# A change to a kernel

A Trainium2 kernel in raw Bass for eight cores. Each change is traced through the code before it is run; then its result is given, and at the end why.

## The inputs

From the reference program:

~~~python
kernel_name = 'mk_flamingo_gated_d1_seqx_r8_f29c62'
~~~

The reference program's inputs, by name, type and shape, before any split over the cores:

~~~text
x: float32 [16, 128, 128]
ctx_1024: float32 [16, 77, 128]
g_xattn: float32 [1]
g_ffn: float32 [1]
L0_xattn_Wq: float32 [128, 128]
L0_xattn_Wkv: float32 [128, 256]
L0_xattn_Wproj: float32 [128, 128]
L0_xattn_q_gamma: float32 [8]
L0_xattn_k_gamma: float32 [8]
L0_ffn_Wg: float32 [128, 8]
L0_ffn_bg: float32 [8]
L0_ffn_W1: float32 [8, 128, 512]
L0_ffn_b1: float32 [8, 512]
L0_ffn_W3: float32 [8, 128, 512]
L0_ffn_b3: float32 [8, 512]
L0_ffn_W2: float32 [8, 512, 128]
L0_ffn_b2: float32 [8, 128]
~~~

## The kernel

This version passes the check below.

~~~python
import numpy as np
import concourse.bass as bass
from concourse import mybir
from concourse.alu_op_type import AluOpType as ALU
from contextlib import ExitStack
CORES = 8
BATCHES = 16
NB = BATCHES // CORES
P = 128
D = 128
T = NB * P
HEADS = 16
HD = D // HEADS
KEYS = 77
KP = KEYS + 1
FF = 512
EXPERTS = 8
FB = FF // P
UNITS = EXPERTS * FB
EW = 3 * FF
SLOT = 32
ROWG = P // SLOT
BLK = HEADS // ROWG
VPITCH = SLOT + HD
NK = NB * KEYS
LN_EPS, RMS_EPS, TOP_EPS = 1e-5, 1e-6, 1e-6
PAIRS = UNITS // 2
EP = FB // 2
LAG = 3
FFB = 4
NCH = 2
A_COLS = dict(wq=D, wkv=2 * D, ctxT=NB * KP, xT=T)
B_COLS = dict(ident=P, gq=HD, gk=HD, bg=EXPERTS, iota=EXPERTS, sel_e=EXPERTS, wg=EXPERTS, b1=UNITS, b3=UNITS,
              b2=D, wp=D)
def places(cols):
    at, start = {}, 0
    for name, width in cols.items():
        at[name] = slice(start, start + width)
        start += width
    return at, start
A_AT, A_W = places(A_COLS)
B_AT, B_W = places(B_COLS)
KV_AT, XT_AT, WP_AT = A_AT["wkv"].start, A_AT["xT"].start, B_AT["wp"].start
ON_VECTOR = (1, 2)
EARLY = 3
WARM = dict(start=10, norm=4, large=4, ln=4, var=3, x2=6)
FIRST_STEPS, STEPS = 5, 3
ADDED = (6, 7, 9, 11, 13)
def piece(k):
    return slice(k * FF, (k + 1) * FF)
def build(nc, in_a, in_b, in_g, in_w, out):
    f32, f32r, u32 = mybir.dt.float32, mybir.dt.float32r, mybir.dt.uint32
    ACT, AX = mybir.ActivationFunctionType, mybir.AxisListType
    with ExitStack() as stack:
        def sb(name, shape, dt=f32):
            return stack.enter_context(nc.sbuf_tensor(name, shape, dt))
        def sem(name):
            return stack.enter_context(nc.semaphore(name))
        a_sb, b_sb = sb("a_sb", [P, A_W]), sb("b_sb", [P, WP_AT])
        xT, wq, wkv = (a_sb[:, A_AT[n]] for n in ("xT", "wq", "wkv"))
        ctxT = a_sb[:, A_AT["ctxT"]].rearrange("p (b t) -> p b t", b=NB)[:, :, 0:KEYS]
        ident, iota, gq, gk = (b_sb[:, B_AT[n]] for n in ("ident", "iota", "gq", "gk"))
        bg, wg = (b_sb[:, B_AT[n]] for n in ("bg", "wg"))
        wp_sb = sb("wp_sb", [P, D])
        wp = wp_sb[:, :]
        b1, b3 = (b_sb[:, B_AT[n]] for n in ("b1", "b3"))
        b2_twice = b_sb[0:2 * EXPERTS, B_AT["b2"]]
        sel_e_raw = b_sb[0:2 * EXPERTS, B_AT["sel_e"]]
        gates = sb("gates", [P, 2])
        w_raw = sb("w_raw", [P, EXPERTS, EW])
        w_hi, w_lo = sb("w_hi", [P, EXPERTS, 2 * FF], f32r), sb("w_lo", [P, EXPERTS, 2 * FF], f32r)
        sel_e = sb("sel_e", [2 * EXPERTS, EXPERTS], f32r)
        mean_w, eps_w = sb("mean_w", [P, P]), sb("eps_w", [P, P])
        center, head_w = sb("center", [P, P]), sb("head_w", [P, P])
        filler = sb("filler", [P, 2 * P], f32r)
        of_head, of_row, of_dim = sb("of_head", [P, HEADS]), sb("of_row", [P, BLK]), sb("of_dim", [P, HD])
        pick = sb("pick", [P, BLK], f32r)
        gam, gcol = sb("gam", [P, HD]), sb("gcol", [P, 1])
        wc, pad = sb("wc", [P, D]), sb("pad", [P, 1])
        bias_q, bias_k, bias_x = sb("bias_q", [P, 1]), sb("bias_k", [P, 1]), sb("bias_x", [P, 1])
        ksq, kln, ky, kt, ku, kg, kn = (sb(n, [P, NK]) for n in ("ksq", "kln", "ky", "kt", "ku", "kg", "kn"))
        xsq, qsq, qln, qy, qt, qu, qg, qS = (
            sb(n, [P, NB, P]) for n in ("xsq", "qsq", "qln", "qy", "qt", "qu", "qg", "qS"))
        kbd = sb("kbd", [P, NB, BLK, KEYS])
        m_t, mS = sb("m_t", [P, NB, P]), sb("mS", [P, NB, P], f32r)
        va, ones = sb("va", [KEYS, NB, ROWG, BLK * VPITCH]), sb("ones", [KEYS, BLK * VPITCH])
        probs = sb("probs", [KEYS, NB, ROWG, BLK * P])
        rden, oT = sb("rden", [P, NB, P]), sb("oT", [P, NB, P])
        wpg, wpc, wsum, wmean = sb("wpg", [P, D]), sb("wpc", [P, D]), sb("wsum", [P, 1]), sb("wmean", [P, 1])
        csq, cln, cy, ct, cu, cg = (sb(n, [P, NB, P]) for n in ("csq", "cln", "cy", "ct", "cu", "cg"))
        x2 = sb("x2", [P, NB, P])
        x2h, x2l = sb("x2h", [P, T], f32r), sb("x2l", [P, T], f32r)
        lg, ex, pr = (sb(n, [P, NB, EXPERTS]) for n in ("lg", "ex", "pr"))
        r4, s4 = sb("r4", [P, NB]), sb("s4", [P, NB])
        top, topi, topf = sb("top", [P, NB, 8]), sb("topi", [P, NB, 8], u32), sb("topf", [P, NB, 2])
        e12, cw = sb("e12", [P, NB, 2, EXPERTS]), sb("cw", [P, NB, EXPERTS])
        c_st = sb("c_st", [P, NB, 2 * EXPERTS], f32r)
        cT = sb("cT", [2 * EXPERTS, T], f32r)
        cbc = sb("cbc", [P, EXPERTS // 2, 2 * T])
        hf = sb("hf", [P, FFB, 2 * T])
        yt, acc = sb("yt", [P, 2, T]), sb("acc", [P, T])
        bank = [stack.enter_context(nc.psum_tensor(f"bank{i}", [P, 512], f32)) for i in range(8)]
        cm_ps, xc_ps, q_ps, k_ps = bank[0][:, 0:D], bank[7][:, 0:T], [bank[1][:, 0:P], bank[2][:, 0:P]], bank[3][:, 0:NK]
        msq_ps, msk_ps, v_ps = [bank[4][:, 0:P], bank[5][:, 0:P]], bank[6][:, 0:NK], bank[0][0:KEYS, 0:T]
        max_ps = [[bank[3], bank[6], bank[4], bank[7]], [bank[5], bank[3], bank[6], bank[5]]]
        mT_ps = bank[0][:, 0:P]
        score = [[bank[1], bank[2], bank[4], bank[7]], [bank[5], bank[3], bank[6], bank[0]]]
        o_ps = [bank[1][:, 0:P], bank[4][:, 0:P]]
        den_ps = [bank[1][:, P:2 * P], bank[2][:, 0:P]]
        c_ps, var_ps = [bank[7][:, 0:P], bank[5][:, 0:P]], [bank[1][:, 0:P], bank[3][:, 0:P]]
        x1_ps = bank[6][:, 0:T]
        lg_ps = bank[2][:, 0:NB * EXPERTS]
        cT_ps, base_ps = bank[3][0:2 * EXPERTS, 0:T], bank[3][:, 0:T]
        cbc_ps = [bank[2], bank[3]]
        up = [(bank[0], bank[1])[(t - (t > 2)) % 2] for t in range(PAIRS)]
        gate = [(bank[4], bank[5])[(t - (t > 2)) % 2] for t in range(PAIRS)]
        up[2], gate[2], up[PAIRS - 1], gate[PAIRS - 1] = bank[3], bank[7], bank[2], bank[3]
        y_ps = [bank[6 + e % 2][:, 0:T] for e in range(EXPERTS - 1)] + [up[PAIRS - 3][:, 0:T]]
        wq_in, kv_in, xT_in, id_in, b_in, wp_in, g_in, out_done = (
            sem(n) for n in ("wq_in", "kv_in", "xT_in", "id_in", "b_in", "wp_in", "g_in", "out_done"))
        w_in = [sem(f"w_in{e}") for e in range(EXPERTS)]
        hi_done = [sem(f"hi_done{e}") for e in range(EXPERTS)]
        lo_done = [sem(f"lo_done{e}") for e in range(EXPERTS)]
        init, pool_init, center_done, head_done, row_done, pick_done, sel_done, tanh_done = (
            sem(n) for n in ("init", "pool_init", "center_done", "head_done", "row_done", "pick_done", "sel_done",
                             "tanh_done"))
        dve_step = sem("dve_step")
        cm_full, wc_done, k_full, xc_full, q_full, v_full = (
            sem(n) for n in ("cm_full", "wc_done", "k_full", "xc_full", "q_full", "v_full"))
        ksq_done, xsq_done, qsq_done, v_done = (sem(n) for n in ("ksq_done", "xsq_done", "qsq_done", "v_done"))
        msk_full, msq_full = sem("msk_full"), sem("msq_full")
        kln_done, ky_done, kt_done, kg_done, ku_done, kn_done, kbd_done = (
            sem(n) for n in ("kln_done", "ky_done", "kt_done", "kg_done", "ku_done", "kn_done", "kbd_done"))
        kbd1_done = sem("kbd1_done")
        qln_done, qy_done, qt_done, qg_done, qu_done, qS_done = (
            sem(n) for n in ("qln_done", "qy_done", "qt_done", "qg_done", "qu_done", "qS_done"))
        max_full, max_done, mT_full = sem("max_full"), sem("max_done"), sem("mT_full")
        mS_done = [sem(f"mS_done{b}") for b in range(NB)]
        score_full, probs_done = sem("score_full"), sem("probs_done")
        den_full, o_full, rden_done, oT_done = (sem(n) for n in ("den_full", "o_full", "rden_done", "oT_done"))
        wpg_done, wpc_done = sem("wpg_done"), sem("wpc_done")
        c_full, csq_done, var_full, x1_full, x1_done = (
            sem(n) for n in ("c_full", "csq_done", "var_full", "x1_full", "x1_done"))
        cln_done, cy_done, ct_done, cg_done, cu_done, x2_done = (
            sem(n) for n in ("cln_done", "cy_done", "ct_done", "cg_done", "cu_done", "x2_done"))
        x2h_done, x2l_done, lg_full, lg_done, ex_done, route_step = (
            sem(n) for n in ("x2h_done", "x2l_done", "lg_full", "lg_done", "ex_done", "route_step"))
        cT_full, cT_done, base_full = (sem(n) for n in ("cT_full", "cT_done", "base_full"))
        up_full, gate_full, silu_done, h_done, down_done = (
            sem(n) for n in ("up_full", "gate_full", "silu_done", "h_done", "down_done"))
        cbc_full, cbc_done, y_read, acc_done, out_ready = (
            sem(n) for n in ("cbc_full", "cbc_done", "y_read", "acc_done", "out_ready"))
        ROUTED = 14
        block = stack.enter_context(nc.Block())
        def nth(b, j):
            return b * ROWG + j
        def rows(r):
            return slice(SLOT * r, SLOT * (r + 1))
        def cols(i):
            return slice(P * i, P * (i + 1))
        def before(t):
            return t - 3 if t in (3, 4) else t - 2
        @block.sync
        def _(sp):
            sp.dma_start(a_sb[:, 0:KV_AT], in_a[:, 0:KV_AT]).then_inc(wq_in, 16)
            sp.dma_start(a_sb[:, KV_AT:XT_AT], in_a[:, KV_AT:XT_AT]).then_inc(kv_in, 16)
            sp.dma_start(a_sb[:, XT_AT:A_W], in_a[:, XT_AT:A_W]).then_inc(xT_in, 16)
            for e in range(EXPERTS):
                sp.dma_start(w_raw[:, e, :], in_w[e, :, :]).then_inc(w_in[e], 16)
            sp.wait_ge(out_ready, NB)
            sp.dma_start(out, acc[:, :]).then_inc(out_done, 16)
            sp.wait_ge(out_done, 16)
        @block.gpsimd
        def _(pool):
            def split_lo(e, k):
                pool.wait_ge(hi_done[e], k + 1)
                s = piece(k)
                nc.gpsimd.tensor_tensor(w_lo[:, e, s], w_raw[:, e, s], w_hi[:, e, s].bitcast(f32),
                                        ALU.subtract).then_inc(lo_done[e], 1)
            nc.gpsimd.memset(m_t[:, :, :], 0.0).then_inc(pool_init, 1)
            nc.gpsimd.memset(va[:, :, :, :], 0.0).then_inc(pool_init, 1)
            nc.gpsimd.memset(ones[:, :], 0.0).then_inc(pool_init, 1)
            pool.wait_ge(pool_init, 3)
            nc.gpsimd.memset(ones[:, :].rearrange("p (i s) -> p i s", i=BLK)[:, :, 0:HD], 1.0).then_inc(pool_init, 1)
            pool.wait_ge(kn_done, 1)
            pool.wait_ge(row_done, 1)
            nc.gpsimd.tensor_tensor(kbd[:, 1, :, :], kn[:, KEYS:NK].unsqueeze(1).to_broadcast([P, BLK, KEYS]),
                                    of_row[:, :].unsqueeze(2).to_broadcast([P, BLK, KEYS]), ALU.mult).then_inc(kbd1_done, 1)
            for e in range(EXPERTS):
                if e == EARLY:
                    pool.wait_ge(x2l_done, NB)
                for k in range(NCH):
                    split_lo(e, k)
        @block.scalar
        def _(act):
            act.dma_start(b_sb[:, 0:P], in_b[:, 0:P]).then_inc(id_in, 16)
            act.dma_start(b_sb[:, P:WP_AT], in_b[:, P:WP_AT]).then_inc(b_in, 16)
            act.dma_start(gates[:, :], in_g).then_inc(g_in, 16)
            nc.scalar.preload_act_table_set("natural_log_exp_and_others")
            for i in range(BLK):
                act.dma_start(wp_sb[rows(i), :], in_b[:, WP_AT:B_W].rearrange("(r i d) c -> i r d c", r=ROWG, i=BLK)[i]
                              ).then_inc(wp_in, 16)
            def split_hi(e, k):
                act.wait_ge(w_in[e], 16)
                s = piece(k)
                nc.scalar.copy(w_hi[:, e, s], w_raw[:, e, s]).then_inc(hi_done[e], 1)
            act.wait_ge(k_full, 1)
            nc.scalar.activation(ksq[:, :], k_ps, ACT.Square).then_inc(ksq_done, 1)
            act.wait_ge(xc_full, 1)
            nc.scalar.activation(xsq[:, :, :].rearrange("p b t -> p (b t)"), xc_ps, ACT.Square).then_inc(xsq_done, 1)
            for b in range(NB):
                act.wait_ge(q_full, b + 1)
                nc.scalar.activation(qsq[:, b, :], q_ps[b], ACT.Square).then_inc(qsq_done, 1)
            act.wait_ge(init, 3)
            act.wait_ge(msk_full, 1)
            nc.scalar.activation(kln[:, :], msk_ps, ACT.Ln, bias=bias_k[:, 0:1]).then_inc(kln_done, 1)
            act.wait_ge(kln_done, 1)
            nc.scalar.activation(ky[:, :], kln[:, :], ACT.Exp, scale=-0.5).then_inc(ky_done, 1)
            act.wait_ge(ky_done, 1)
            nc.scalar.activation(kt[:, :], ky[:, :], ACT.Square).then_inc(kt_done, 1)
            for b in range(NB):
                act.wait_ge(msq_full, b + 1)
                nc.scalar.activation(qln[:, b, :], msq_ps[b], ACT.Ln, bias=bias_q[:, 0:1]).then_inc(qln_done, 1)
                act.wait_ge(qln_done, b + 1)
                nc.scalar.activation(qy[:, b, :], qln[:, b, :], ACT.Exp, scale=-0.5).then_inc(qy_done, 1)
                act.wait_ge(qy_done, b + 1)
                nc.scalar.activation(qt[:, b, :], qy[:, b, :], ACT.Square).then_inc(qt_done, 1)
            act.wait_ge(pool_init, 3)
            act.wait_ge(v_full, 1)
            for b in range(NB):
                nc.scalar.copy(va[:, b, :, :].rearrange("p i (r s) -> p r i s", r=ROWG)[:, :, :, 0:HD],
                               v_ps[:, cols(b)].rearrange("p (r i d) -> p r i d", r=ROWG, i=BLK)).then_inc(v_done, 1)
            nc.scalar.preload_act_table_set("exp_and_others")
            act.wait_ge(g_in, 16)
            nc.scalar.activation(gates[:, :], gates[:, :], ACT.Tanh).then_inc(tanh_done, 1)
            act.wait_ge(b_in, 16)
            nc.scalar.copy(sel_e[:, :], sel_e_raw).then_inc(sel_done, 1)
            for k in range(NCH):
                split_hi(0, k)
            act.wait_ge(mT_full, 1)
            nc.scalar.copy(mS[:, 0, :], mT_ps).then_inc(mS_done[0], 1)
            for b in range(NB):
                act.wait_ge(score_full, ROWG * (b + 1))
                for r in range(ROWG):
                    nc.scalar.activation(probs[:, b, r, :], score[b][r][0:KEYS, :], ACT.Exp).then_inc(probs_done, 1)
            def square(b):
                act.wait_ge(c_full, b + 1)
                nc.scalar.activation(csq[:, b, :], c_ps[b], ACT.Square).then_inc(csq_done, 1)
            def root(b):
                act.wait_ge(var_full, b + 1)
                nc.scalar.activation(cln[:, b, :], var_ps[b], ACT.Ln, bias=bias_x[:, 0:1]).then_inc(cln_done, 1)
                act.wait_ge(cln_done, b + 1)
                nc.scalar.activation(cy[:, b, :], cln[:, b, :], ACT.Exp, scale=-0.5).then_inc(cy_done, 1)
                act.wait_ge(cy_done, b + 1)
                nc.scalar.activation(ct[:, b, :], cy[:, b, :], ACT.Square).then_inc(ct_done, 1)
            def x2_high(b):
                act.wait_ge(x2_done, b + 1)
                nc.scalar.copy(x2h[:, cols(b)], x2[:, b, :]).then_inc(x2h_done, 1)
            square(0)
            nc.scalar.preload_act_table_set("natural_log_exp_and_others")
            root(0)
            square(1)
            x2_high(0)
            root(1)
            x2_high(1)
            act.wait_ge(lg_done, 1)
            nc.scalar.activation(ex[:, :, :], lg[:, :, :], ACT.Exp).then_inc(ex_done, 1)
            nc.scalar.preload_act_table_set("silu_and_others")
            def silu(t):
                act.wait_ge(up_full, t + 1)
                if t >= FFB:
                    act.wait_ge(down_done, t - FFB + 1)
                for k in range(2):
                    nc.scalar.activation(hf[:, t % FFB, k * T:(k + 1) * T], up[t][:, k * T:(k + 1) * T], ACT.Silu,
                                         bias=b1[:, 2 * t + k:2 * t + k + 1]).then_inc(silu_done, 1)
            def broadcast(g):
                act.wait_ge(cbc_full, g + 1)
                nc.scalar.copy(cbc[:, g, :], cbc_ps[g % 2][:, :]).then_inc(cbc_done, 1)
            late = [(e, k) for e in range(EARLY, EXPERTS) for k in range(NCH)]
            for t in range(PAIRS):
                silu(t)
                if t == 4:
                    act.wait_ge(cT_full, 1)
                    nc.scalar.copy(cT[:, :], cT_ps).then_inc(cT_done, 1)
                if 5 <= t < 5 + EXPERTS // 2:
                    broadcast(t - 5)
                if late:
                    split_hi(*late.pop(0))
        @block.vector
        def _(dve):
            ve = nc.vector
            steps = [0]
            def link(ins):
                steps[0] += 1
                ins.then_inc(dve_step, 1)
                dve.wait_ge(dve_step, steps[0])
            def hold():
                return ve.memset(pad[:, :], 0.0)
            ve.memset(filler[:, :].bitcast(f32), 1.0).then_inc(init, 1)
            ve.memset(mean_w[:, :], 1.0 / D).then_inc(init, 1)
            ve.memset(eps_w[:, :], RMS_EPS / D)
            ve.memset(bias_q[:, :], RMS_EPS * LN_EPS)
            ve.memset(bias_x[:, :], LN_EPS)
            ve.memset(bias_k[:, :], RMS_EPS).then_inc(init, 1)
            dve.wait_ge(id_in, 16)
            ve.tensor_scalar(center[:, :], ident, 1.0 / D, None, ALU.subtract).then_inc(center_done, 1)
            dve.wait_ge(cm_full, 1)
            ve.tensor_tensor(wc[:, :], wq, cm_ps, ALU.subtract).then_inc(wc_done, 1)
            link(ve.tensor_reduce(of_head[:, :], ident.rearrange("p (h d) -> p h d", d=HD), AX.X, ALU.add))
            ve.tensor_scalar(head_w[:, :].rearrange("p (h d) -> p h d", d=HD),
                             of_head[:, :].unsqueeze(2).to_broadcast([P, HEADS, HD]), 1.0 / HD, None,
                             ALU.mult).then_inc(head_done, 1)
            ve.tensor_reduce(of_row[:, :], of_head[:, :].rearrange("p (r i) -> p i r", i=BLK), AX.X,
                             ALU.add).then_inc(row_done, 1)
            ve.tensor_reduce(pick[:, :], ident.rearrange("p (r s) -> p s r", r=ROWG)[:, 0:BLK, :], AX.X,
                             ALU.max).then_inc(pick_done, 1)
            ve.tensor_reduce(of_dim[:, :], ident.rearrange("p (h d) -> p d h", d=HD), AX.X, ALU.add)
            dve.wait_ge(b_in, 16)
            link(ve.scalar_tensor_tensor(out=gam[:, :], in0=gk, scalar=-0.5 * float(HD) ** -0.5, in1=gq,
                                         op0=ALU.mult, op1=ALU.mult))
            link(ve.tensor_tensor(gam[:, :], gam[:, :], of_dim[:, :], ALU.mult))
            link(ve.tensor_reduce(gcol[:, :], gam[:, :], AX.X, ALU.add))
            dve.wait_ge(ky_done, 1)
            ve.scalar_tensor_tensor(out=kg[:, :], in0=k_ps, scalar=gcol[:, 0:1], in1=ky[:, :],
                                    op0=ALU.mult, op1=ALU.mult).then_inc(kg_done, 1)
            dve.wait_ge(kt_done, 1)
            ve.scalar_tensor_tensor(out=ku[:, :], in0=msk_ps, scalar=RMS_EPS, in1=kt[:, :],
                                    op0=ALU.add, op1=ALU.mult).then_inc(ku_done, 1)
            dve.wait_ge(ku_done, 1)
            ve.scalar_tensor_tensor(out=kn[:, :], in0=ku[:, :], scalar=-3.0, in1=kg[:, :],
                                    op0=ALU.add, op1=ALU.mult).then_inc(kn_done, 1)
            dve.wait_ge(kn_done, 1)
            ve.tensor_tensor(kbd[:, 0, :, :], kn[:, 0:KEYS].unsqueeze(1).to_broadcast([P, BLK, KEYS]),
                             of_row[:, :].unsqueeze(2).to_broadcast([P, BLK, KEYS]), ALU.mult).then_inc(kbd_done, 1)
            for b in range(NB):
                dve.wait_ge(qy_done, b + 1)
                ve.scalar_tensor_tensor(out=qg[:, b, :], in0=q_ps[b], scalar=-0.5, in1=qy[:, b, :],
                                        op0=ALU.mult, op1=ALU.mult).then_inc(qg_done, 1)
                dve.wait_ge(qt_done, b + 1)
                ve.scalar_tensor_tensor(out=qu[:, b, :], in0=msq_ps[b], scalar=RMS_EPS * LN_EPS, in1=qt[:, b, :],
                                        op0=ALU.add, op1=ALU.mult).then_inc(qu_done, 1)
                dve.wait_ge(qu_done, b + 1)
                ve.scalar_tensor_tensor(out=qS[:, b, :], in0=qu[:, b, :], scalar=-3.0, in1=qg[:, b, :],
                                        op0=ALU.add, op1=ALU.mult).then_inc(qS_done, 1)
            dve.wait_ge(pool_init, 1)
            for b in range(NB):
                for r in range(ROWG):
                    dve.wait_ge(max_full, nth(b, r) + 1)
                    ve.tensor_reduce(m_t[:, b, SLOT * r:SLOT * r + BLK],
                                     max_ps[b][r][:, 0:BLK * KEYS].rearrange("p (i t) -> p i t", i=BLK),
                                     AX.X, ALU.max, negate=True).then_inc(max_done, 1)
            dve.wait_ge(mT_full, 2)
            ve.tensor_copy(mS[:, 1, :], mT_ps).then_inc(mS_done[1], 1)
            for e in ON_VECTOR:
                dve.wait_ge(w_in[e], 16)
                for k in range(NCH):
                    ve.tensor_copy(w_hi[:, e, piece(k)], w_raw[:, e, piece(k)]).then_inc(hi_done[e], 1)
            dve.wait_ge(tanh_done, 1)
            dve.wait_ge(wp_in, 16 * BLK)
            ve.tensor_scalar(wpg[:, :], wp, gates[:, 0:1], None, ALU.mult).then_inc(wpg_done, 1)
            dve.wait_ge(wpg_done, 1)
            link(ve.tensor_reduce(wsum[:, :], wpg[:, :], AX.X, ALU.add))
            link(ve.tensor_scalar(wmean[:, :], wsum[:, :], 1.0 / D, None, ALU.mult))
            ve.tensor_scalar(wpc[:, :], wpg[:, :], wmean[:, 0:1], None, ALU.subtract).then_inc(wpc_done, 1)
            for b in range(NB):
                dve.wait_ge(den_full, b + 1)
                if b == 0:
                    dve.wait_ge(o_full, 1)
                ve.reciprocal(rden[:, b, :], den_ps[b]).then_inc(rden_done, 1)
                dve.wait_ge(rden_done, b + 1)
                dve.wait_ge(o_full, b + 1)
                ve.tensor_tensor(oT[:, b, :], o_ps[b], rden[:, b, :], ALU.mult).then_inc(oT_done, 1)
            def normed(b):
                dve.wait_ge(cy_done, b + 1)
                ve.scalar_tensor_tensor(out=cg[:, b, :], in0=c_ps[b], scalar=-0.5, in1=cy[:, b, :],
                                        op0=ALU.mult, op1=ALU.mult).then_inc(cg_done, 1)
                dve.wait_ge(ct_done, b + 1)
                ve.scalar_tensor_tensor(out=cu[:, b, :], in0=var_ps[b], scalar=LN_EPS, in1=ct[:, b, :],
                                        op0=ALU.add, op1=ALU.mult).then_inc(cu_done, 1)
                dve.wait_ge(cu_done, b + 1)
                dve.wait_ge(cg_done, b + 1)
                ve.scalar_tensor_tensor(out=x2[:, b, :], in0=cu[:, b, :], scalar=-3.0, in1=cg[:, b, :],
                                        op0=ALU.add, op1=ALU.mult).then_inc(x2_done, 1)
            def x2_low(b):
                dve.wait_ge(x2h_done, b + 1)
                ve.tensor_tensor(x2l[:, cols(b)], x2[:, b, :], x2h[:, cols(b)].bitcast(f32),
                                 ALU.subtract).then_inc(x2l_done, 1)
            normed(0)
            x2_low(0)
            normed(1)
            x2_low(1)
            dve.wait_ge(lg_full, NB)
            link(ve.tensor_tensor(lg[:, :, :], lg_ps.rearrange("p (b e) -> p b e", b=NB),
                                  bg.unsqueeze(1).to_broadcast([P, NB, EXPERTS]), ALU.add))
            link(ve.tensor_reduce(r4[:, :], lg[:, :, :], AX.X, ALU.max))
            ve.tensor_tensor(lg[:, :, :], lg[:, :, :], r4[:, :].unsqueeze(2).to_broadcast([P, NB, EXPERTS]),
                             ALU.subtract).then_inc(lg_done, 1)
            dve.wait_ge(x1_full, 1)
            ve.tensor_copy(acc[:, :], x1_ps).then_inc(x1_done, 1)
            routed = [0]
            def route(ins):
                routed[0] += 1
                ins.then_inc(route_step, 1)
            def wide(ap, n):
                return ap.unsqueeze(2).to_broadcast([P, NB, n])
            def each_batch(op):
                hold()
                for b in range(NB):
                    ins = op(b)
                return ins
            def after_exp():
                dve.wait_ge(ex_done, 1)
                return ve.tensor_reduce(s4[:, :], ex[:, :, :], AX.X, ALU.add)
            pairs = [P, NB, 2, EXPERTS]
            router = [
                after_exp,
                lambda: ve.reciprocal(r4[:, :], s4[:, :]),
                lambda: ve.tensor_tensor(pr[:, :, :], ex[:, :, :], wide(r4[:, :], EXPERTS), ALU.mult),
                lambda: each_batch(lambda b: ve.max(top[:, b, :], pr[:, b, :])),
                lambda: each_batch(lambda b: ve.max_index(topi[:, b, :], top[:, b, :], pr[:, b, :])),
                lambda: ve.tensor_copy(topf[:, :, :], topi[:, :, 0:2]),
                lambda: ve.scalar_tensor_tensor(out=s4[:, :], in0=top[:, :, 0], scalar=TOP_EPS, in1=top[:, :, 1],
                                                op0=ALU.add, op1=ALU.add),
                lambda: ve.reciprocal(r4[:, :], s4[:, :]),
                lambda: ve.scalar_tensor_tensor(out=top[:, :, 0:2], in0=top[:, :, 0:2], scalar=gates[:, 1:2],
                                                in1=wide(r4[:, :], 2), op0=ALU.mult, op1=ALU.mult),
                lambda: ve.tensor_tensor(e12[:, :, :, :], iota.unsqueeze(1).unsqueeze(1).to_broadcast(pairs),
                                         topf[:, :, :].unsqueeze(3).to_broadcast(pairs), ALU.is_equal),
                lambda: ve.tensor_tensor(e12[:, :, :, :], e12[:, :, :, :],
                                         top[:, :, 0:2].unsqueeze(3).to_broadcast(pairs), ALU.mult),
                lambda: ve.tensor_tensor(cw[:, :, :], e12[:, :, 0, :], e12[:, :, 1, :], ALU.add),
                lambda: ve.tensor_copy(c_st[:, :, 0:EXPERTS], cw[:, :, :]),
                lambda: ve.tensor_tensor(c_st[:, :, EXPERTS:2 * EXPERTS], cw[:, :, :],
                                         c_st[:, :, 0:EXPERTS].bitcast(f32), ALU.subtract),
            ]
            assert ROUTED == len(router)
            def router_steps(n):
                for _ in range(min(n, len(router))):
                    if routed[0]:
                        dve.wait_ge(route_step, routed[0])
                    route(router.pop(0)())
            def hidden(t):
                dve.wait_ge(gate_full, t + 1)
                for k in range(2):
                    dve.wait_ge(silu_done, 2 * t + k + 1)
                    s = slice(k * T, (k + 1) * T)
                    ve.scalar_tensor_tensor(out=hf[:, t % FFB, s], in0=gate[t][:, s],
                                            scalar=b3[:, 2 * t + k:2 * t + k + 1], in1=hf[:, t % FFB, s],
                                            op0=ALU.add, op1=ALU.mult).then_inc(h_done, 1)
                router_steps(STEPS)
            def weigh_last():
                dve.wait_ge(down_done, PAIRS)
                dve.wait_ge(acc_done, EXPERTS - 1)
                last, halves = (EXPERTS - 1) % 2, [cols(b) for b in range(NB)]
                for s in halves:
                    ve.tensor_tensor(yt[:, last, s], y_ps[-1][:, s], cbc[:, EXPERTS // 2 - 1, T:2 * T][:, s],
                                     ALU.mult).then_inc(y_read, 1)
                dve.wait_ge(acc_done, EXPERTS)
                for b, s in enumerate(halves):
                    dve.wait_ge(y_read, EXPERTS + b)
                    ve.tensor_tensor(acc[:, s], acc[:, s], yt[:, last, s], ALU.add).then_inc(out_ready, 1)
            def weigh(e):
                dve.wait_ge(down_done, EP * (e + 1))
                dve.wait_ge(cbc_done, e // 2 + 1)
                if e >= 2:
                    dve.wait_ge(acc_done, e)
                ve.tensor_tensor(yt[:, e % 2, :], y_ps[e], cbc[:, e // 2, e % 2 * T:(e % 2 + 1) * T],
                                 ALU.mult).then_inc(y_read, 1)
            def add(e):
                dve.wait_ge(y_read, e + 1)
                dve.wait_ge(acc_done, e + 1)
                ve.tensor_tensor(acc[:, :], acc[:, :], yt[:, e % 2, :], ALU.add).then_inc(acc_done, 1)
            router_steps(FIRST_STEPS)
            for t in range(PAIRS):
                hidden(t)
                if t == 5:
                    dve.wait_ge(base_full, 1)
                    dve.wait_ge(x1_done, 1)
                    ve.tensor_tensor(acc[:, :], base_ps, acc[:, :], ALU.add).then_inc(acc_done, 1)
                if t in ADDED:
                    weigh(ADDED.index(t))
                    add(ADDED.index(t))
            weigh(EXPERTS - 3)
            add(EXPERTS - 3)
            weigh(EXPERTS - 2)
            add(EXPERTS - 2)
            weigh_last()
        @block.tensor
        def _(pe):
            def three(dst, a_hi, a_lo, b_hi, b_lo, start=True, stop=True):
                nc.tensor.matmul(dst, a_hi, b_hi, start=start, stop=False)
                nc.tensor.matmul(dst, a_lo, b_hi, start=False, stop=False)
                return nc.tensor.matmul(dst, a_hi, b_lo, start=False, stop=stop)
            def mm(dst, a, b, start=True, stop=True, **more):
                return nc.tensor.matmul(dst, a, b, start=start, stop=stop, **more)
            def warm(n, into):
                for _ in range(n):
                    nc.tensor.matmul(into[:, 0:2 * P], filler[:, 0:P], filler[:, :], start=True, stop=True)
            pe.wait_ge(init, 3)
            warm(WARM["start"], bank[6])
            pe.wait_ge(wq_in, 16)
            mm(cm_ps, mean_w[:, :], wq).then_inc(cm_full, 1)
            pe.wait_ge(kv_in, 16)
            mm(k_ps, wkv[:, 0:D], ctxT).then_inc(k_full, 1)
            pe.wait_ge(xT_in, 16)
            pe.wait_ge(center_done, 1)
            mm(xc_ps, center[:, :], xT).then_inc(xc_full, 1)
            pe.wait_ge(wc_done, 1)
            for b in range(NB):
                mm(q_ps[b], wc[:, :], xT[:, cols(b)]).then_inc(q_full, 1)
            pe.wait_ge(head_done, 1)
            pe.wait_ge(ksq_done, 1)
            mm(msk_ps, head_w[:, :], ksq[:, :]).then_inc(msk_full, 1)
            pe.wait_ge(xsq_done, 1)
            for b in range(NB):
                mm(msq_ps[b], eps_w[:, :], xsq[:, b, :], stop=False)
                pe.wait_ge(qsq_done, b + 1)
                mm(msq_ps[b], head_w[:, :], qsq[:, b, :], start=False).then_inc(msq_full, 1)
            for b in range(NB):
                ins = mm(v_ps[:, cols(b)], ctxT[:, b, :], wkv[:, D:2 * D])
            ins.then_inc(v_full, 1)
            warm(WARM["norm"], bank[7])
            def largest(b, r):
                mm(max_ps[b][r][:, 0:BLK * KEYS], qS[rows(r), b, :],
                   kbd[rows(r), b, :, :].rearrange("p i t -> p (i t)")).then_inc(max_full, 1)
            def turn_max(b):
                nc.tensor.transpose(mT_ps, m_t[:, b, :], ident).then_inc(mT_full, 1)
            def scores(b):
                for i in range(BLK):
                    for r in range(ROWG):
                        mm(score[b][r][0:KEYS, cols(i)], kbd[rows(r), b, i, :], qS[rows(r), b, :],
                           start=(i == 0), stop=False, skip_group_check=True)
            def less_max(b):
                for i in range(BLK):
                    for r in range(ROWG):
                        ins = mm(score[b][r][0:KEYS, cols(i)],
                                 pick[rows(r), i:i + 1].to_broadcast([SLOT, KEYS]), mS[rows(r), b, :],
                                 start=False, stop=True, skip_group_check=True)
                        if i == BLK - 1:
                            ins.then_inc(score_full, 1)
            def weighted(b, r):
                for i in range(BLK):
                    ins = mm(o_ps[b][rows(i), :], va[:, b, i, rows(r)], probs[:, b, r, cols(i)],
                             start=(r == 0), stop=(r == ROWG - 1), skip_group_check=True)
                if r == ROWG - 1:
                    ins.then_inc(o_full, 1)
            def summed(b, r):
                for i in range(BLK):
                    ins = mm(den_ps[b][rows(i), :], ones[:, rows(r)], probs[:, b, r, cols(i)],
                             start=(r == 0 and b == 1), stop=(r == ROWG - 1), skip_group_check=True)
                if r == ROWG - 1:
                    ins.then_inc(den_full, 1)
            def centered(b):
                mm(c_ps[b], center[:, :], xT[:, cols(b)], stop=False)
                pe.wait_ge(oT_done, b + 1)
                pe.wait_ge(wpc_done, 1)
                mm(c_ps[b], wpc[:, :], oT[:, b, :], start=False).then_inc(c_full, 1)
            def variance(b):
                pe.wait_ge(csq_done, b + 1)
                mm(var_ps[b], mean_w[:, :], csq[:, b, :]).then_inc(var_full, 1)
            pe.wait_ge(kbd_done, 1)
            pe.wait_ge(qS_done, 1)
            for r in range(ROWG):
                largest(0, r)
            pe.wait_ge(kbd1_done, 1)
            pe.wait_ge(qS_done, 2)
            largest(1, 0)
            pe.wait_ge(v_done, NB)
            warm(WARM["large"], bank[0])
            pe.wait_ge(max_done, 1)
            largest(1, 1)
            pe.wait_ge(max_done, 2)
            largest(1, 2)
            pe.wait_ge(max_done, ROWG)
            turn_max(0)
            scores(0)
            pe.wait_ge(max_done, ROWG + 1)
            largest(1, 3)
            pe.wait_ge(pick_done, 1)
            pe.wait_ge(mS_done[0], 1)
            less_max(0)
            pe.wait_ge(max_done, 2 * ROWG)
            turn_max(1)
            pe.wait_ge(pool_init, 4)
            pe.wait_ge(probs_done, 1)
            weighted(0, 0)
            summed(0, 0)
            pe.wait_ge(mS_done[1], 1)
            scores(1)
            less_max(1)
            for r in range(1, ROWG):
                pe.wait_ge(probs_done, r + 1)
                weighted(0, r)
                summed(0, r)
            for r in range(ROWG):
                pe.wait_ge(probs_done, nth(1, r) + 1)
                summed(1, r)
                weighted(1, r)
                if r == 0:
                    centered(0)
            pe.wait_ge(wpg_done, 1)
            mm(x1_ps, ident, xT, stop=False)
            mm(x1_ps[:, cols(0)], wpg[:, :], oT[:, 0, :], start=False, stop=False)
            variance(0)
            warm(WARM["ln"], bank[0])
            centered(1)
            mm(x1_ps[:, cols(1)], wpg[:, :], oT[:, 1, :], start=False).then_inc(x1_full, 1)
            warm(WARM["var"], bank[0])
            variance(1)
            warm(WARM["x2"], bank[0])
            for b in range(NB):
                pe.wait_ge(x2_done, b + 1)
                mm(lg_ps[:, b * EXPERTS:(b + 1) * EXPERTS], x2[:, b, :], wg).then_inc(lg_full, 1)
            pe.wait_ge(x2h_done, NB)
            pe.wait_ge(x2l_done, NB)
            def up_gate(t):
                e = t // EP
                if t % EP == 0:
                    pe.wait_ge(hi_done[e], NCH)
                    pe.wait_ge(lo_done[e], NCH)
                for m, (dst, full) in enumerate(((up[t], up_full), (gate[t], gate_full))):
                    if t == PAIRS - 1:
                        pe.wait_ge(cbc_done, EXPERTS // 2)
                    elif t > 2:
                        pe.wait_ge(h_done if m else silu_done, 2 * before(t) + 2)
                    for k in range(2):
                        c = m * FF + (2 * (t % EP) + k) * P
                        ins = three(dst[:, k * T:(k + 1) * T], w_hi[:, e, c:c + P], w_lo[:, e, c:c + P],
                                    x2h[:, :], x2l[:, :])
                    ins.then_inc(full, 1)
            def down(t):
                e = t // EP
                if t == 0:
                    pe.wait_ge(x1_done, 1)
                if t % EP == 0 and e == EXPERTS - 1:
                    pe.wait_ge(silu_done, 2 * (PAIRS - 3) + 2)
                elif t % EP == 0 and e >= 2:
                    pe.wait_ge(y_read, e - 1)
                for k in range(2):
                    pe.wait_ge(h_done, 2 * t + k + 1)
                    f = 2 * (t % EP) + k
                    c = 2 * FF + f * P
                    ins = mm(y_ps[e], w_raw[:, e, c:c + P], hf[:, t % FFB, k * T:(k + 1) * T],
                             start=(f == 0), stop=(f == FB - 1))
                ins.then_inc(down_done, 1)
            def weights(g):
                for k in range(2):
                    ins = mm(cbc_ps[g % 2][:, k * T:(k + 1) * T],
                             sel_e[:, 2 * g + k:2 * g + k + 1].to_broadcast([2 * EXPERTS, P]), cT[:, :])
                ins.then_inc(cbc_full, 1)
            for t in range(LAG):
                up_gate(t)
            for t in range(PAIRS):
                if t == 2:
                    pe.wait_ge(route_step, ROUTED)
                    pe.wait_ge(silu_done, 6)
                    for b in range(NB):
                        ins = nc.tensor.transpose(cT_ps[:, cols(b)], c_st[:, b, :].bitcast(f32), ident)
                    ins.then_inc(cT_full, 1)
                if t + LAG < PAIRS - 1:
                    up_gate(t + LAG)
                if t + LAG == PAIRS - 2:
                    up_gate(PAIRS - 1)
                if t == 3:
                    pe.wait_ge(acc_done, 1)
                    weights(1)
                if t in (4, 5):
                    pe.wait_ge(cbc_done, t - 3)
                    weights(t - 2)
                down(t)
                if t == 2:
                    pe.wait_ge(cT_done, 1)
                    mm(base_ps, b2_twice, cT[:, :].bitcast(f32)).then_inc(base_full, 1)
                    pe.wait_ge(sel_done, 1)
                    weights(0)
_PROGRAM = {}
def program():
    if "nc" not in _PROGRAM:
        nc = bass.Bass("TRN2", target_bir_lowering=False)
        f32 = mybir.dt.float32
        shapes = {"in_a": (P, A_W), "in_b": (P, B_W), "in_g": (P, 2), "in_w": (EXPERTS, P, EW)}
        args = [nc.dram_tensor(n, s, f32, kind="ExternalInput").ap() for n, s in shapes.items()]
        out = nc.dram_tensor("out_T", (D, T), f32, kind="ExternalOutput").ap()
        build(nc, *args, out)
        _PROGRAM["nc"] = nc
    return _PROGRAM["nc"]
def kernel(x, ctx_1024, g_xattn, g_ffn, L0_xattn_Wq, L0_xattn_Wkv, L0_xattn_Wproj, L0_xattn_q_gamma,
           L0_xattn_k_gamma, L0_ffn_Wg, L0_ffn_bg, L0_ffn_W1, L0_ffn_b1, L0_ffn_W3, L0_ffn_b3, L0_ffn_W2, L0_ffn_b2):
    from concourse.bass_utils import run_bass_kernel_spmd
    x, ctx = np.asarray(x), np.asarray(ctx_1024)
    def rows(a, n=P):
        return np.repeat(np.asarray(a).reshape(1, -1), n, axis=0)
    def tall(a):
        a = np.asarray(a)
        return np.concatenate([a, np.zeros((P - a.shape[0], a.shape[1]), np.float32)], axis=0)
    def blocks(a):
        return np.asarray(a).reshape(UNITS, P).T
    def turned(a):
        return a.transpose(2, 0, 1).reshape(D, -1)
    sel_e = np.concatenate([np.eye(EXPERTS, dtype=np.float32)] * 2, axis=0)
    keys = np.concatenate([ctx, ctx[:, KEYS - 1:]], axis=1)
    weights = np.concatenate([np.asarray(L0_ffn_W1), np.asarray(L0_ffn_W3),
                              np.asarray(L0_ffn_W2).reshape(EXPERTS, FB, P, D).transpose(0, 2, 1, 3)
                              .reshape(EXPERTS, P, FF)], axis=2)
    in_maps = []
    for c in range(CORES):
        mine = slice(NB * c, NB * (c + 1))
        a = dict(xT=turned(x[mine]), ctxT=turned(keys[mine]), wq=np.asarray(L0_xattn_Wq), wkv=np.asarray(L0_xattn_Wkv))
        b = dict(x=x[mine].transpose(1, 0, 2).reshape(P, T), ident=np.eye(P, dtype=np.float32),
                 gq=rows(L0_xattn_q_gamma), gk=rows(L0_xattn_k_gamma),
                 bg=rows(L0_ffn_bg),
                 iota=rows(np.arange(EXPERTS, dtype=np.float32)), wg=np.asarray(L0_ffn_Wg), b1=blocks(L0_ffn_b1),
                 b3=blocks(L0_ffn_b3), sel_e=tall(sel_e), wp=np.asarray(L0_xattn_Wproj),
                 b2=tall(np.concatenate([np.asarray(L0_ffn_b2)] * 2, axis=0)))
        in_maps.append({"in_a": np.ascontiguousarray(np.concatenate([a[n] for n in A_COLS], axis=1)),
                        "in_b": np.ascontiguousarray(np.concatenate([b[n] for n in B_COLS], axis=1)),
                        "in_g": np.concatenate([rows(g_xattn), rows(g_ffn)], axis=1), "in_w": weights})
    r = run_bass_kernel_spmd(program(), in_maps, core_ids=list(range(CORES)))
    outs = [r.results[c]["out_T"].reshape(D, NB, P).transpose(1, 2, 0) for c in range(CORES)]
    return np.ascontiguousarray(np.concatenate(outs, axis=0))
~~~

## The check

Each version is built for the chip and then run in the instruction-level simulator with its race detector on. The run must end, and the outputs must be finite and agree with the reference within bounds. A version can fail by a data race, a semaphore race, a deadlock, NaN or inf, wrong values, a read of memory that it has not written, or a refusal by the build. The simulator fills memory that was never written with NaN and refuses most reads of bytes that still belong to an earlier tile.

## Change 1, to the kernel above

~~~diff
--- before.py
+++ after.py
@@ -45,7 +45,8 @@
 EARLY = 3
 WARM = dict(start=10, norm=4, large=4, ln=4, var=3, x2=6)
 FIRST_STEPS, STEPS = 5, 3
-ADDED = (6, 7, 9, 11, 13)
+ADDED = (6, 7, 9, 10, 12)
+SHARED = (5, 7, 9, 11)
 def piece(k):
     return slice(k * FF, (k + 1) * FF)
 def build(nc, in_a, in_b, in_g, in_w, out):
@@ -282,8 +283,8 @@
                 if t == 4:
                     act.wait_ge(cT_full, 1)
                     nc.scalar.copy(cT[:, :], cT_ps).then_inc(cT_done, 1)
-                if 5 <= t < 5 + EXPERTS // 2:
-                    broadcast(t - 5)
+                if t in SHARED:
+                    broadcast(SHARED.index(t))
                 if late:
                     split_hi(*late.pop(0))
         @block.vector
@@ -650,28 +651,33 @@
                 ins.then_inc(cbc_full, 1)
             for t in range(LAG):
                 up_gate(t)
-            for t in range(PAIRS):
-                if t == 2:
-                    pe.wait_ge(route_step, ROUTED)
-                    pe.wait_ge(silu_done, 6)
-                    for b in range(NB):
-                        ins = nc.tensor.transpose(cT_ps[:, cols(b)], c_st[:, b, :].bitcast(f32), ident)
-                    ins.then_inc(cT_full, 1)
-                if t + LAG < PAIRS - 1:
-                    up_gate(t + LAG)
-                if t + LAG == PAIRS - 2:
-                    up_gate(PAIRS - 1)
-                if t == 3:
+            def turn_weights():
+                pe.wait_ge(route_step, ROUTED)
+                pe.wait_ge(silu_done, 6)
+                for b in range(NB):
+                    ins = nc.tensor.transpose(cT_ps[:, cols(b)], c_st[:, b, :].bitcast(f32), ident)
+                ins.then_inc(cT_full, 1)
+            def bias_out():
+                pe.wait_ge(cT_done, 1)
+                mm(base_ps, b2_twice, cT[:, :].bitcast(f32)).then_inc(base_full, 1)
+            for e in range(EXPERTS):
+                if e == 1:
+                    turn_weights()
+                if e + 1 < EXPERTS:
+                    for k in range(EP):
+                        if EP * (e + 1) + k >= LAG:
+                            up_gate(EP * (e + 1) + k)
+                if e == 2:
                     pe.wait_ge(acc_done, 1)
                     weights(1)
-                if t in (4, 5):
-                    pe.wait_ge(cbc_done, t - 3)
-                    weights(t - 2)
-                down(t)
-                if t == 2:
-                    pe.wait_ge(cT_done, 1)
-                    mm(base_ps, b2_twice, cT[:, :].bitcast(f32)).then_inc(base_full, 1)
+                if e in (3, 4):
+                    pe.wait_ge(cbc_done, e - 2)
+                    weights(e - 1)
+                for k in range(EP):
+                    down(EP * e + k)
+                if e == 1:
                     pe.wait_ge(sel_done, 1)
+                    bias_out()
                     weights(0)
 _PROGRAM = {}
 def program():
~~~

### Trace

1. The diff, hunk by hunk.
   - Constants: `ADDED` goes from (6, 7, 9, 11, 13) to (6, 7, 9, 10, 12). `SHARED = (5, 7, 9, 11)` is new.
   - Scalar: `broadcast(g)` moves from t = 5, 6, 7, 8 to t = 5, 7, 9, 11. It touches `cbc`, banks 2 and 3, `cbc_full` and `cbc_done`.
   - Tensor: the loop over t becomes a loop over experts. Two `up_gate`s are followed by two `down`s, and the transposes, `base_ps` and `weights` are placed anew. This touches banks 0–7 and raises `up_full`, `gate_full`, `cT_full`, `base_full`, `cbc_full` and `down_done`.

2. Constants: PAIRS = 16, EP = 2, LAG = 3, FFB = 4. The tensor order becomes:
   - up 0, 1, 2 first.
   - e=0: up 3 (pair 2 is skipped by `>= LAG`), down 0, 1.
   - e=1: transposes, up 4, 5, down 2, 3, base, weights 0.
   - e=2: up 6, 7, weights 1, down 4, 5.
   - e=3: up 8, 9, weights 2, down 6, 7.
   - e=4: up 10, 11, weights 3, down 8, 9.
   - e=5: up 12, 13, down 10, 11.
   - e=6: up 14, 15, down 12, 13.
   - e=7: down 14, 15.

   Every pair appears once in both series, in rising order, so the counts of `up_full`, `gate_full` and `down_done` keep their meaning. `weights` goes 0, 1, 2, 3, and `cbc_full` ends at 4.

3. Banks of `up`/`gate`: t=0 is 0/4, t=1 is 1/5, t=2 is 3/7, odd t from 3 to 13 is 0/4, even t from 4 to 14 is 1/5, and t=15 is 2/3. `up_gate(t)` waits for silu and hidden of t-2 (t-3 for t = 3, 4). That is the last user of the same pair of banks: 3 after 0, 4 after 1, 5 after 3. These waits are inside `up_gate` and moved with it.

4. Can `silu` and `up_gate` now block each other? `silu(t)` waits `down_done` t-3. At stage e the tensor queue has issued 2e downs, and it needs silu of 2e and 2e+1 before up 2e+3. `silu(2e+1)` needs `down_done` 2e-2, which is fewer than 2e. At e=6, `silu(13)` needs 10 downs and 12 are issued. Then `silu(14)` needs 11 and `silu(15)` needs 12. No block arises here.

5. First stages. Up 3 needs silu 0 and hidden 0. Down 0 waits `x1_done`, then h_done 1 and 2; down 1 needs h_done 4. `turn_weights` waits `route_step` 14. The router issues 5 steps, then 3 in each of hidden 0, 1, 2, which reaches 14 after hidden 2. Hidden 2 needs silu 2 and up 2, and up 2 is already issued. `silu_done` 6 frees bank 3, which was `up[2]`. Up 5 needs h_done 8, hidden 3, from up 3 at e=0; silu 3 has no down wait. All are met.

6. Bank 7 is both `gate[2]` and `y_ps[1]`. Down 2 itself waits only h_done 5 for its first matmul, while hidden 2 reads the second half until 6. Is there a collision? Up 5 stands ahead of down 2 and waits `h_done` 2*3+2 = 8, so both reads of bank 7 are complete. Closed.

7. Bank 3 at e=1: `cT_ps` is written, Scalar copies it at t=4 after `silu(4)` (up_full 5, down_done 1, both supplied by earlier tensor work), and `cT_done` is waited in `bias_out` before `base_ps` overwrites it. Downs 2 and 3 ahead need h_done 8, already seen. Then `weights(0)` writes bank 2, last used by `lg_ps`. Vector read that before `lg_done`, well ahead of the router steps that PE waited on. `sel_done` and `cT_done` both precede its reads. The swap of `sel_done` to before `bias_out` is harmless, since Scalar makes it before the attention.

8. e=2: up 6 needs silu 4 and hidden 4; up 7 needs silu 5 and hidden 5. `silu(5)` needs `down_done` 2. The wait `acc_done` 1 comes from Vector after hidden 5, with `base_full` already issued at the end of e=1. This orders the read of `base_ps` before `weights(1)` rewrites bank 3. Down 4 waits `y_read` 1, made by `weigh(0)` at t=6. Hidden 6 needs up 6 and `silu(6)`, whose down_done 3 is met by downs 0–3. `weigh(0)` needs down_done 2 and cbc_done 1. `broadcast(0)` at t=5 needs cbc_full 1, already given, and does not depend on down 4. No cycle.

9. e=3: up 9 needs hidden 7. Hidden 7 follows `weigh(0)` and `add(0)` on Vector, now satisfied. `weights(2)` into bank 2 waits cbc_done 1. Down 6 waits y_read 2: `weigh(1)` at t=7 needs down_done 4 and cbc_done 1. `broadcast(1)` at t=7 needs cbc_full 2 from e=2. Fine.

10. e=4: up 11 needs silu 9 and hidden 9. `silu(9)` needs down_done 6. `broadcast(2)` at t=9 needs cbc_full 3 from e=3. `weights(3)` waits cbc_done 2, so bank 3 has been read. Down 8 waits y_read 3: `weigh(2)` at t=9 needs down_done 6, cbc_done 2 and acc_done 2, which is base plus `add(0)`. All earlier.

11. The moved entries of `ADDED`. At t=10, `weigh(3)` needs down_done 8 (downs 6, 7 at e=3) and cbc_done 2. Down 10 at e=5 waits y_read 4; up 12 before it needs only hidden 10. Up 13 needs hidden 11, after `weigh(3)`; no wait of `weigh(3)` names a later down. At t=12, `weigh(4)` needs down_done 10 (e=4), cbc_done 3 (t=9) and acc_done 4. Down 12 waits y_read 5. With the old value 13, hidden 13 would also come first; of the downs `silu(13)` needs only `down_done` 10, so either would serve.

12. `broadcast(3)` at t=11 needs cbc_full 4 from e=4. Up 15 waits cbc_done 4 at e=6 for banks 2 and 3, each read by broadcasts 2 and 3. The splits after the broadcasts include expert 6 at t = 6, 7 for up 12 and expert 7 at t = 8, 9 for up 14. `broadcast(1)` and `broadcast(2)` ahead of them depend on e=2 and e=3 only, so `hi_done` and Pool's `lo_done` arrive.

13. Y banks: e and e-2 share bank 6 or 7, and `y_read` e-1 says `weigh(e-2)` has read it. For e=7 bank 0 is `up[13]`; `silu_done` 28 covers silu 13. Hidden reads gate banks 4 and 5, not bank 0. After the loop, `weigh(5)` needs 12 downs and `weigh(6)` needs 14 and cbc_done 4, then `weigh_last` needs 16 and acc_done 8 = 1 + 7. The `cbc` halves for expert 7 are covered by that cbc_done 4.

14. `hf` slots: `silu(t)` overwrites slot t % 4 only after down t-4, by its own wait. `yt` slots: `weigh(e)` waits acc_done e, so `add(e-2)` has read the slot. Each counter involved has one producing engine, and the waited number identifies its increment. The names `SHARED`, `turn_weights` and `bias_out` are defined before use, and no operand changes shape.

15. No fault was met. The riskiest access is down 2 into bank 7, closed by `h_done` 8 inside up 5; next is `weights(1)` into bank 3, closed by `acc_done` 1. The waits advance without a cycle through all eight stages, so the forecast is a pass.

Verdict before the run: it passes the check (chance of passing: 95 in 100).

### Result

The version passed the check. It also gave the right result on a Trainium2 chip.

## Why change 1 passed

A near version deadlocked:

~~~text
DeadlockException: Deadlock detected!
simulate(): machine quiescent with 5 timeline(s) still parked — deadlock:
  Core 0: ACT waits for PE, PE waits for ACT.
  Core 0: ACT is stuck at I-245 (EventSemaphore, just before kernel.py:278): cbc_full (Sem205) is 3 and must be >= 4. PE I-1030 (Matmult, kernel.py:495) would add 1, but comes 16 instructions after I-1014, where PE is stuck.
  Core 0: PE is stuck at I-1014 (EventSemaphore, just before kernel.py:491): silu_done (Sem202) is 18 and must be >= 20. ACT I-251 (Activation, kernel.py:274) would add 1, but comes 6 instructions after I-245, where ACT is stuck; 13 more instructions would add to it.
[cut]
~~~

From that version to this one:

~~~diff
--- before.py
+++ after.py
@@ -46,5 +46,6 @@
 WARM = dict(start=10, norm=4, large=4, ln=4, var=3, x2=6)
 FIRST_STEPS, STEPS = 5, 3
-ADDED = (6, 7, 9, 11, 13)
+ADDED = (6, 7, 9, 10, 12)
+SHARED = (5, 7, 9, 11)
 def piece(k):
     return slice(k * FF, (k + 1) * FF)
@@ -283,6 +284,6 @@
                     act.wait_ge(cT_full, 1)
                     nc.scalar.copy(cT[:, :], cT_ps).then_inc(cT_done, 1)
-                if 5 <= t < 5 + EXPERTS // 2:
-                    broadcast(t - 5)
+                if t in SHARED:
+                    broadcast(SHARED.index(t))
                 if late:
                     split_hi(*late.pop(0))
~~~

The likeliest break was `broadcast(3)` on Scalar. At stage e = 4 PE issues `up_gate(10)`, `up_gate(11)` and only then `weights(3)`, which raises `cbc_full` to 4. Inside `up_gate(11)`, `pe.wait_ge(h_done if m else silu_done, 2 * before(t) + 2)` asks for `silu_done` 20, meaning `silu(9)`.

In the near version, `if 5 <= t < 5 + EXPERTS // 2:` ran `broadcast(3)` at t = 8, in front of `silu(9)` on Scalar's queue. The message shows that ring: ACT wants `cbc_full` 4 and has 3, while PE wants `silu_done` 20 and has 18, which is silus 0 to 8.

`SHARED = (5, 7, 9, 11)` puts `broadcast(3)` after `silu(11)`. By then `silu(9)` has run, PE passes `up_gate(11)` and reaches `weights(3)`.

By the wait counts, `broadcast(0)` to `broadcast(2)` at their old places, t = 5 to 7, close no ring. `weights(2)` follows `up_gate(9)`, which asks for `silu_done` 16, already made when `broadcast(2)` stands at t = 7. The old `ADDED` also closes none by those counts (not run separately). The rule comes from the code and the message: a wait holds every later instruction of its engine.

The trace in hindsight. The forecast was right. Steps 10 and 12 together decided it: up 11 needs silu 9, and `broadcast(3)` now stands at t = 11. Step 15 nevertheless ranked down 2 and bank 7 as the riskiest access, while the near version's run shows the Scalar–PE ring around `cbc_full` 4.

Step 3, "`up_gate(t)` waits for silu and hidden of t-2", is false for t = 15, which waits `cbc_done` 4 for both banks, and for t = 0 to 2, which wait for neither. Step 11, "up 12 before it needs only hidden 10", is false: it also waits `hi_done[6]` 2, `lo_done[6]` 2 and `silu_done` 22. Step 12 supplies the splits. Step 4, "it needs silu of 2e and 2e+1 before up 2e+3", is false for e = 0, where up 3 asks only for silu 0, and for e = 6, where up 15 asks for `cbc_done` 4 and not for silu 13. Step 13, "Hidden reads gate banks 4 and 5", leaves out bank 7 for hidden 2 and bank 3 for hidden 15; that it does not read bank 0 is true.

The result settles the deadlock doubts of steps 4, 8 to 12.

To carry over. When matmuls are regrouped so that a producer stands behind more of them, find the wait in front of that producer and check that the consumer's wait comes after every instruction of its own engine that the producer's engine still needs to get past that wait.
